# Reworked schedule for the last two batches: four-bank score ring, paired score issue, new slots for the value products

A Trainium2 kernel in raw Bass, reviewed for correctness before it was run.

## The reference

~~~python
import numpy as np
import jax
import jax.numpy as jnp
def _softmax(x, axis=-1):
    return jax.nn.softmax(x, axis=axis)
def _gelu(x):
    return jax.nn.gelu(x, approximate=True)
def _silu(x):
    return jax.nn.silu(x)
def _sigmoid(x):
    return jax.nn.sigmoid(x)
def _layernorm(x, axis=-1, eps=1e-05):
    m = jnp.mean(x, axis=axis, keepdims=True)
    v = jnp.var(x, axis=axis, keepdims=True)
    return (x - m) / jnp.sqrt(v + eps)
def _scatter_add(tgt, idx, src, axis=0):
    return tgt.at[idx].add(src)
def _segment_sum(src, seg, n):
    return jax.ops.segment_sum(src, seg, n)
kernel_name = 'mk_xattn_seq_d1_seqx_r4_0bd340'
def setup_inputs(seed: int=0):
    np.random.seed(seed)
    _w = jnp.asarray
    def _rec_inputs():
        import jax
        import jax.numpy as jnp
        _rk = jax.random.key(seed)
        x = -0.0002928 + 1 * jax.random.normal(jax.random.fold_in(_rk, 1), (8, 112, 256), jnp.float32)
        _lenS = 112 - jax.random.randint(jax.random.fold_in(_rk, 7), (8,), 0, max(1, 112 // 4) + 1, jnp.int32)
        _lenS2 = 375 - jax.random.randint(jax.random.fold_in(_rk, 8), (8,), 0, max(1, 375 // 4) + 1, jnp.int32)
        _ctx_1024P = jax.random.normal(jax.random.fold_in(_rk, 11), (8, 16, 256), jnp.float32)
        _ctx_1024c = jax.random.dirichlet(jax.random.fold_in(_rk, 511), 0.3 * jnp.ones((16,), jnp.float32), (8, 375))
        _ctx_1024t = jnp.einsum('bsk,bkd->bsd', _ctx_1024c, _ctx_1024P)
        _ctx_1024t = _ctx_1024t * jax.lax.rsqrt(jnp.mean(jnp.square(_ctx_1024t)) + 1e-12) * 0.953939
        ctx_1024 = -1.39393e-06 + 0.999914 * (_ctx_1024t + 0.3 * jax.random.normal(jax.random.fold_in(_rk, 611), (8, 375, 256), jnp.float32))
        return (x, ctx_1024)
    x, ctx_1024 = _rec_inputs()
    def _L0_xattn_setup():
        import jax, jax.numpy as jnp
        import numpy as np
        D_MODEL = 256
        N_HEADS = 16
        D_K = D_MODEL // N_HEADS
        LN_EPS = 1e-05
        def _attention(query, key_value, W_qkv, b_qkv, W_o, b_o, ln_gamma, ln_beta):
            B, Sq, _ = query.shape
            Skv = key_value.shape[1]
            Wq, Wk, Wv = (W_qkv[:D_MODEL], W_qkv[D_MODEL:2 * D_MODEL], W_qkv[2 * D_MODEL:])
            bq, bk, bv = (b_qkv[:D_MODEL], b_qkv[D_MODEL:2 * D_MODEL], b_qkv[2 * D_MODEL:])
            Q = (query @ Wq.T + bq).reshape(B, Sq, N_HEADS, D_K).transpose(0, 2, 1, 3)
            K = (key_value @ Wk.T + bk).reshape(B, Skv, N_HEADS, D_K).transpose(0, 2, 1, 3)
            V = (key_value @ Wv.T + bv).reshape(B, Skv, N_HEADS, D_K).transpose(0, 2, 1, 3)
            scores = jnp.einsum('bhqd,bhkd->bhqk', Q.astype(jnp.float32), K.astype(jnp.float32))
            scores = scores / np.sqrt(D_K)
            attn = jax.nn.softmax(scores, axis=-1)
            context = jnp.einsum('bhqk,bhkd->bhqd', attn, V.astype(jnp.float32)).astype(query.dtype)
            context = context.transpose(0, 2, 1, 3).reshape(B, Sq, D_MODEL)
            output = context @ W_o.T + b_o
            x = output + query
            mu = jnp.mean(x, axis=-1, keepdims=True)
            var = jnp.mean(jnp.square(x - mu), axis=-1, keepdims=True)
            return (x - mu) / jnp.sqrt(var + LN_EPS) * ln_gamma + ln_beta
        key = jax.random.key(seed)
        ks = jax.random.split(key, 8)
        B, Sq, Skv = (2, 512, 512)
        scale = 1.0 / np.sqrt(D_MODEL)
        return {'query': jax.random.normal(ks[0], (B, Sq, D_MODEL), dtype=jnp.float32), 'key_value': jax.random.normal(ks[1], (B, Skv, D_MODEL), dtype=jnp.float32), 'W_qkv': jax.random.normal(ks[2], (3 * D_MODEL, D_MODEL), dtype=jnp.float32) * scale, 'b_qkv': jax.random.normal(ks[3], (3 * D_MODEL,), dtype=jnp.float32) * 0.01, 'W_o': jax.random.normal(ks[4], (D_MODEL, D_MODEL), dtype=jnp.float32) * scale, 'b_o': jax.random.normal(ks[5], (D_MODEL,), dtype=jnp.float32) * 0.01, 'ln_gamma': jnp.ones((D_MODEL,), dtype=jnp.float32), 'ln_beta': jnp.zeros((D_MODEL,), dtype=jnp.float32)}
    _L0_xattn_all = _L0_xattn_setup()
    _L0_xattn_in = {k: v for k, v in _L0_xattn_all.items() if k in ('W_qkv', 'b_qkv', 'W_o', 'b_o', 'ln_gamma', 'ln_beta')}
    del _L0_xattn_all
    return {'x': x, 'ctx_1024': ctx_1024, 'L0_xattn_W_qkv': _L0_xattn_in['W_qkv'], 'L0_xattn_b_qkv': _L0_xattn_in['b_qkv'], 'L0_xattn_W_o': _L0_xattn_in['W_o'], 'L0_xattn_b_o': _L0_xattn_in['b_o'], 'L0_xattn_ln_gamma': _L0_xattn_in['ln_gamma'], 'L0_xattn_ln_beta': _L0_xattn_in['ln_beta']}
def reference(x, ctx_1024, L0_xattn_W_qkv, L0_xattn_b_qkv, L0_xattn_W_o, L0_xattn_b_o, L0_xattn_ln_gamma, L0_xattn_ln_beta):
    import jax
    import jax.numpy as jnp
    def _L0_xattn_ref(query, key_value, W_qkv, b_qkv, W_o, b_o, ln_gamma, ln_beta):
        import jax, jax.numpy as jnp
        import numpy as np
        D_MODEL = 256
        N_HEADS = 16
        D_K = D_MODEL // N_HEADS
        LN_EPS = 1e-05
        def _attention(query, key_value, W_qkv, b_qkv, W_o, b_o, ln_gamma, ln_beta):
            B, Sq, _ = query.shape
            Skv = key_value.shape[1]
            Wq, Wk, Wv = (W_qkv[:D_MODEL], W_qkv[D_MODEL:2 * D_MODEL], W_qkv[2 * D_MODEL:])
            bq, bk, bv = (b_qkv[:D_MODEL], b_qkv[D_MODEL:2 * D_MODEL], b_qkv[2 * D_MODEL:])
            Q = (query @ Wq.T + bq).reshape(B, Sq, N_HEADS, D_K).transpose(0, 2, 1, 3)
            K = (key_value @ Wk.T + bk).reshape(B, Skv, N_HEADS, D_K).transpose(0, 2, 1, 3)
            V = (key_value @ Wv.T + bv).reshape(B, Skv, N_HEADS, D_K).transpose(0, 2, 1, 3)
            scores = jnp.einsum('bhqd,bhkd->bhqk', Q.astype(jnp.float32), K.astype(jnp.float32))
            scores = scores / np.sqrt(D_K)
            attn = jax.nn.softmax(scores, axis=-1)
            context = jnp.einsum('bhqk,bhkd->bhqd', attn, V.astype(jnp.float32)).astype(query.dtype)
            context = context.transpose(0, 2, 1, 3).reshape(B, Sq, D_MODEL)
            output = context @ W_o.T + b_o
            x = output + query
            mu = jnp.mean(x, axis=-1, keepdims=True)
            var = jnp.mean(jnp.square(x - mu), axis=-1, keepdims=True)
            return (x - mu) / jnp.sqrt(var + LN_EPS) * ln_gamma + ln_beta
        return _attention(query, key_value, W_qkv, b_qkv, W_o, b_o, ln_gamma, ln_beta)
    x = _L0_xattn_ref(x, ctx_1024, L0_xattn_W_qkv, L0_xattn_b_qkv, L0_xattn_W_o, L0_xattn_b_o, L0_xattn_ln_gamma, L0_xattn_ln_beta)
    return x
_drawn_inputs = setup_inputs
def setup_inputs(seed=0):
    import zlib
    import numpy as np
    out = dict(_drawn_inputs(seed))
    spreads = {'L0_xattn_ln_gamma': (1.0, 0.2), 'L0_xattn_ln_beta': (0.0, 0.1)}
    factors = {'L0_xattn_b_qkv': 6.502, 'L0_xattn_b_o': 6.178}
    for name, (base, spread) in spreads.items():
        noise = np.random.default_rng([zlib.crc32(name.encode()), seed]).standard_normal(out[name].shape)
        drawn = base * np.exp(spread * noise) if base else spread * noise
        out[name] = jnp.asarray(drawn.astype(out[name].dtype))
    for name, factor in factors.items():
        out[name] = (out[name] * factor).astype(out[name].dtype)
    return out
~~~

## The kernel before

This version passed the check below.

Parts that the change does not touch are left out, as marked.

~~~python
from contextlib import ExitStack
import numpy as np
import concourse.bass as bass
from concourse import mybir
F32 = mybir.dt.float32
F32R = mybir.dt.float32r
ACT = mybir.ActivationFunctionType
ALU = mybir.AluOpType
AX_X = mybir.AxisListType.X
B, Q, KV, D, H, DK = 8, 112, 375, 256, 16, 16
EPS = 1e-5
PART = 128
EC = D // PART
NC = 3
KC = KV // NC
KVP = KV + 1
NP = H // 2
NG = H // 4
UNITS = NG * NC
GB = 3
VW = DK + 1
SIDES = 2 * DK
KROW = NP * KVP
Q_STACKS = ((0, 1), (1, 3), (3, 6), (6, B))
NQ = len(Q_STACKS)
HP = NP // 2
SPREAD = PART // SIDES
PRODUCTS = ((0, 0), (0, 1), (1, 0))
AHEAD, V_AHEAD = 3, 2
VR = V_AHEAD + 1
PR = 3 * NC
MR = 3
U_OUT, U_OT, U_BIAS, U_Q, U_CONTEXT = 0, 6, 0, 11, 5
U_K = ((9, 11), (8, 10))
U_V = (2, 3, 4)
HALF = UNITS // 2
NORM_WITH = {3: 0, 4: 1, 5: 2, 6: 3, 7: 5}
U_MT = (8, 7, 6, 6, 6, 6, 5)
EARLY_HEADS = 16
EARLY_JOBS = {1: ("Q", 1, 0), 3: ("Q", 1, 1), 5: ("V", 1, 0), 7: ("V", 1, 1), 9: ("MT", 0, 0), 10: ("V", 1, 2),
              13: ("K", 2, 0), 15: ("K", 2, 1)}
FIRST_JOBS = {1: (("MT", 0, 1),), 5: (("Q", 2, 0),), 6: (("Q", 2, 1),)}
# ... lines 43 to 64 left out
JOBS = (M0_JOBS, M1_JOBS, S0_JOBS, S1_JOBS)
HEADS = (2, 2, 2, 1, 2, 1, 1, 1, 2, 1, 1, 1)
FIRST_HEADS = ((2, 2, 2, 2, 2, 2, 2, 2, 1, 1, 1, 1), (2, 2, 2, 2, 2, 2, 1, 1, 1, 1, 1, 1))
MAX_HEADS = []
for _n in range(B * UNITS):
    _h = MAX_HEADS[-1].stop if MAX_HEADS else EARLY_HEADS
    _i, _u = divmod(_n, UNITS)
    MAX_HEADS.append(range(_h, min(B * H, _h + (FIRST_HEADS[_i] if _i < len(FIRST_HEADS) else HEADS)[_u])))
assert MAX_HEADS[-1].stop == B * H
def build(nc, x_nat, xT, ctxT, wT, woT, b_cols, bv_cols, b_o, gamma, beta, out):
    ctx = ExitStack()
    with ctx:
        def sb(name, shape, dt=F32):
            return ctx.enter_context(nc.sbuf_tensor(name, shape, dt))
        def sem(name):
            return ctx.enter_context(nc.semaphore(name))
# ... lines 81 to 96 left out
        x_hl = (q_stack[3][:, :, :, :, :].rearrange("p s a b q -> p (s a b q)")[:, 0:2 * EC * B * Q]
                .rearrange("p (s e n) -> p s e n", s=2, e=EC))
        v_sb = [sb(f"v_sb{i}", [PART, NC, H, VW]) for i in range(VR)]
        ident = sb("ident", [PART, PART])
        bqk = sb("bqk", [PART, 4])
# ... lines 102 to 105 left out
        mx = [sb(f"mx{i}", [Q, 2, NP]) for i in range(2)]
        shift = [sb(f"shift{i}", [2 * NP, 2, Q], F32R) for i in range(2)]
        o_raw = [sb(f"o_raw{i}", [PART, NG * Q]) for i in range(2)]
        bv_rows = o_raw[1][:, 0:EC * Q].rearrange("p (e q) -> p e q", e=EC)
        shift_half = [sb(f"shift_half{t}", [NP, 2, Q], F32R) for t in range(2)]
        rden = sb("rden", [Q, H, 1])
        o_norm = [sb(f"o_norm{i}", [Q, H, DK]) for i in range(2)]
        o_normT = [sb(f"o_normT{i}", [PART, EC, Q]) for i in range(2)]
        z = [sb(f"z{i}", [Q, D]) for i in range(2)]
        stats = sb("stats", [Q, 6])
        mv = [sb(f"mv{i}", [Q, 2]) for i in range(2)]
        var_eps = sb("var_eps", [Q, 1])
        minus_half = sb("minus_half", [Q, 1])
        rstd = sb("rstd", [Q, 1])
        yo = [sb(f"yo{i}", [Q, D]) for i in range(2)]
        def bank(name):
            return ctx.enter_context(nc.psum_tensor(name, [PART, 512], F32))
        st_bank = [bank(f"st_bank{i}") for i in range(2)]
        mx_bank = [bank(f"mx_bank{i}") for i in range(MR)]
        pv_bank = bank("pv_bank")
        m_bank = [bank(f"m_bank{i}") for i in range(2)] + st_bank
        bqk_in, bv_in, const_in, xb_in = sem("bqk_in"), sem("bv_in"), sem("const_in"), sem("xb_in")
        w_in = [sem(f"w_in{k}") for k in range(3)]
        x_in = [sem(f"x_in{g}") for g in range(NQ)]
        c_in = [sem(f"c_in{i}") for i in range(2)]
        q_in = [[sem(f"q_in{k}_{side}") for side in range(2)] for k in range(NQ)]
        k_in = [[sem(f"k_in{i}_{t}") for t in range(2)] for i in range(3)]
        shift_in = [sem(f"shift_in{i}") for i in range(2)]
        half_in = [sem(f"half_in{t}") for t in range(2)]
        stored = [sem(f"stored{i}") for i in range(2)]
        w_hi, w_lo, wv_lo, x_hi, x_lo = sem("w_hi"), sem("w_lo"), sem("wv_lo"), sem("x_hi"), sem("x_lo")
        c_hi, c_lo, c_pad = sem("c_hi"), sem("c_lo"), sem("c_pad")
        ident_clear, ident_ready = sem("ident_clear"), sem("ident_ready")
        pv_clear = sem("pv_clear")
        k_ones = [sem(f"k_ones{i}") for i in range(3)]
        q_clear = [sem(f"q_clear{k}") for k in range(NQ)]
        v_ones, bv_ready = sem("v_ones"), sem("bv_ready")
        m_full = [sem(f"m_full{i}") for i in range(len(JOBS))]
        q_hi, q_lo, k_hi, k_lo = sem("q_hi"), sem("q_lo"), sem("k_hi"), sem("k_lo")
        k_taken = sem("k_taken")
        v_ready = sem("v_ready")
        max_full, max_read = sem("max_full"), sem("max_read")
        shift_hi, shift_ready = sem("shift_hi"), sem("shift_ready")
        st_full, exp_done, pv_done = sem("st_full"), sem("exp_done"), sem("pv_done")
        o_raw_ready, rden_ready = sem("o_raw_ready"), sem("rden_ready")
        o_norm_ready, o_normT_ready = sem("o_norm_ready"), sem("o_normT_ready")
        bias_ready, xb_ready = sem("bias_ready"), sem("xb_ready")
        z_ready, stats_ready, mv_ready = sem("z_ready"), sem("stats_ready"), sem("mv_ready")
        half_ready, var_ready = sem("half_ready"), sem("var_ready")
        last_taken = [sem(f"last_taken{k}") for k in range(3)]
        last_norm, half_normT = sem("last_norm"), sem("half_normT")
        last_scaled, last_ready = sem("last_scaled"), sem("last_ready")
        rstd_ready, y_ready, y_scaled, yo_ready = sem("rstd_ready"), sem("y_ready"), sem("y_scaled"), sem("yo_ready")
        W_ORDER = (1, 0, 2)
        WIDE = UNITS * (B - 2) + 4
        LATE = WIDE + 2
        SINGLE = UNITS * (B - 1) + NC
        wide_ring = st_bank + mx_bank[0:2]
        LAST = (slice(0, 2), slice(2, 3), slice(3, 4))
        def pv_of(b, g):
            return pv_bank if b < B - 1 or g != NG // 2 else mx_bank[2]
        def take_last(copy, k):
            at = slice(LAST[k].start * Q, LAST[k].stop * Q)
            copy(o_raw[(B - 1) % 2][:, at], pv_of(B - 1, LAST[k].start)[:, at]).then_inc(last_taken[k], 1)
        def st_of(n):
            return st_bank[n % 2] if n < WIDE else wide_ring[(n - WIDE) % len(wide_ring)]
        WARM = 4
        def q_stack_of(b):
            return [b0 <= b < b1 for b0, b1 in Q_STACKS].index(True)
        def m_job(*job):
            m = [job in jobs for jobs in JOBS].index(True)
            return m, JOBS[m].index(job)
        last_read = {
            "Q": lambda k, t: (q_lo, 2 * k + t + 1),
            "K": lambda b, t: (k_lo, 2 * b + t + 1) if b < AHEAD else (k_taken, 2 * (b - AHEAD) + t + 1),
            "V": lambda b, n: (v_ready, 2 * b + n + 1),
            "BIAS": lambda: (bias_ready, 1),
            "MT": lambda b, *half: ((o_normT_ready, NORM_WITH[b] + 1) if b in NORM_WITH else
                                    (shift_ready, half[0] + 1 if b == 0 else b + 2)),
            "OT": lambda b: (o_norm_ready, b + 1),
            "ONT": lambda b: (o_normT_ready, b + 1),
            "OUT": lambda b: (z_ready, b + 1),
            "OT_LAST": lambda k: (last_norm, k + 1),
            "ONT_HALF": lambda k: (half_normT, k + 1),
        }
        def wait_full(eng, *job):
            m, n = m_job(*job)
            eng.wait_ge(m_full[m], n + 1)
            return m_bank[m]
        def q_pair(a):
            return 2 * (a % HP) + a // HP
        def q_parts(k):
            return q_first if k == 0 else q_hl
        def q_width(k):
            return (Q_STACKS[k][1] - Q_STACKS[k][0]) * Q
        def q_rows(k):
            return slice(Q_STACKS[k][0] * Q, Q_STACKS[k][1] * Q)
        def stack_q(queue, k, side):
            n = Q_STACKS[k][1] - Q_STACKS[k][0]
            queue.wait_ge(q_hi, 2 * k + 2)
            queue.wait_ge(q_lo, 2 * k + 2)
            queue.wait_ge(q_clear[k], 1)
            for slot, part in enumerate((0, 0, 1)):
                first = SPREAD * DK * side + slot
                to = q_stack[k][first:first + SPREAD * (DK - 1) + 1:SPREAD, side, :, :, :]
                at = 64 * side
                queue.dma_start(
                    to.rearrange("d a b q -> d a (b q)").bitcast(F32),
                    q_parts(k)[at:at + 64, part, :, 0:n, :].rearrange("r t b q -> r t (b q)").bitcast(F32)
                ).then_inc(q_in[k][side], 16)
        def stack_shift_half(queue, t, part):
            row = SPREAD * (part + 1) - 1
            to = q_stack[0][row:row + 1, :, :, 0, :].rearrange("p s a q -> p (s a) q")
# ... lines 219 to 222 left out
        def _(sp):
# ... lines 224 to 243 left out
            def stack_k(b, t):
                sp.wait_ge(k_hi, 2 * b + t + 1)
                sp.wait_ge(k_lo, 2 * b + t + 1)
                if b >= 3:
                    sp.wait_ge(st_full, UNITS * (b - 2))
                else:
                    sp.wait_ge(k_ones[b], 1)
                for slot, part in enumerate((0, 1, 0)):
# ... lines 252 to 256 left out
            def store(b):
                if b < B - 1:
                    sp.wait_ge(yo_ready, b + 1)
                else:
                    sp.wait_ge(last_ready, 1)
                sp.dma_start(out[b], yo[b % 2][:, :]).then_inc(stored[b % 2], 16)
# ... lines 263 to 283 left out
            for i in range(B):
# ... lines 285 to 291 left out
                if i in (0, 3):
                    for side in range(2):
                        stack_q(sp, 2 if i == 0 else 3, side)
                if i >= 3:
                    store(i - 3)
# ... lines 297 to 397 left out
        def _(act):
# ... lines 399 to 409 left out
            def context_hi(b):
                act.wait_ge(c_in[b % 2], 16 * (b // 2 + 1))
                if b < 2:
                    act.wait_ge(c_pad, b + 1)
                else:
                    wait_full(act, "V", b - 2, 1)
                nc.scalar.copy(c_hl[b % 2][:, 0, :, :], c_raw[b % 2][:, :, :]).then_inc(c_hi, 1)
# ... lines 417 to 441 left out
            def v_part(b, n):
                src = wait_full(act, "V", b, n)
                if b >= VR:
                    act.wait_ge(pv_done, NG * (b - VR + 1))
                else:
                    act.wait_ge(v_ones, b + 1)
                c0, chunks = (0, 2) if n == 0 else (2, 1)
                nc.scalar.copy(v_sb[b % VR][0:KC, c0:c0 + chunks, :, 0:DK],
                               src[0:KC, 0:chunks * D].rearrange("p (c h d) -> p c h d", c=chunks, h=H)
# ... lines 451 to 461 left out
            context_hi(1)
            for n in range(2):
                v_part(0, n)
            x_hi_part(1)
            for t in range(2):
                k_hi_part(1, t)
            context_hi(2)
            for t in range(2):
                q_hi_part(1, t)
            v_part(1, 0)
            for k in range(2, NQ):
                x_hi_part(k)
            act.wait_ge(shift_hi, 1)
            stack_shift_half(act, 0, 0)
            v_part(1, 1)
            for t in range(2):
                k_hi_part(2, t)
            context_hi(3)
            act.wait_ge(w_lo, 2)
            act.wait_ge(wv_lo, 1)
            def take_o(b):
                act.wait_ge(pv_done, NG * (b + 1))
                if b == 1:
                    wait_full(act, "BIAS")
                if b >= 2:
                    m, n = m_job("OT", b - 2)
                    act.wait_ge(m_full[m], n + 1)
                nc.scalar.copy(o_raw[b % 2][:, :], pv_bank[:, 0:NG * Q]).then_inc(o_raw_ready, 1)
            def take_first_half():
                act.wait_ge(pv_done, NG * (B - 1) + LAST[0].stop)
                wait_full(act, "OT", B - 3)
                take_last(nc.scalar.copy, 0)
            def take_half_t(k):
                src = wait_full(act, "ONT_HALF", k)
                nc.scalar.copy(o_normT[(B - 1) % 2][:, k, :], src[:, 0:Q]).then_inc(half_normT, 1)
            def take_o_norm_t(b, *job):
                src = wait_full(act, *job)
                if job[0] == "MT":
                    act.wait_ge(shift_ready, job[1] + 2)
                nc.scalar.copy(o_normT[b % 2][:, :, :],
                               src[:, 0:EC * Q].rearrange("p (k q) -> p k q", k=EC)).then_inc(o_normT_ready, 1)
            for i in range(B):
                for u in range(UNITS):
                    n = UNITS * i + u
                    act.wait_ge(st_full, n + 1)
                    if n >= PR:
                        act.wait_ge(pv_done, (n - PR) // NC + 1)
                    nc.scalar.activation(
                        p_tile[0:KC, n % PR, :, :],
                        st_of(n)[0:KC, 0:4 * Q].rearrange("p (j q) -> p j q", j=4),
                        ACT.Exp, scale=float(DK) ** -0.5).then_inc(exp_done, 1)
                    if u == 1 and i == 0:
                        act.wait_ge(shift_ready, 2)
                        for part in range(2):
                            stack_shift_half(act, 1, part)
                    if u == (1 if i < B - 1 else 2) and i >= 1:
                        take_o(i - 1)
                    if i + V_AHEAD < B and u in U_V[1:]:
                        v_part(i + V_AHEAD, u - U_V[1])
                    if i == 0 and u in (5, 6):
                        q_hi_part(2, u - 5)
                    if i + AHEAD < B and u in U_K[min(i, 1)]:
                        take_k(i + AHEAD, U_K[min(i, 1)].index(u))
                    if u == U_Q and i in (1, 2):
                        q_hi_part(3, i - 1)
                    if u == U_CONTEXT and i + AHEAD + 1 < B:
                        context_hi(i + AHEAD + 1)
                    if i + 1 < B and u == min(U_MT[i] + 1, UNITS - 1):
                        if i + 1 in NORM_WITH:
                            take_o_norm_t(NORM_WITH[i + 1], "MT", i + 1)
                    if u == 3 and i == 6:
                        take_o_norm_t(4, "ONT", 4)
                    if u == 6 and i == B - 1:
                        take_o_norm_t(B - 2, "ONT", B - 2)
                    if u == 9 and i == B - 1:
                        take_first_half()
            act.wait_ge(pv_done, NG * B)
            take_last(nc.scalar.copy, 2)
            take_half_t(0)
            take_half_t(1)
        @block.vector
        def _(dve):
            for i in range(2):
                nc.vector.memset(c_raw[i][:, :, KV:KVP], 0.0).then_inc(c_pad, 1)
            nc.vector.memset(v_sb[0][:, :, :, :], 1.0).then_inc(v_ones, 1)
            nc.vector.memset(pv_bank[:, :], 0.0).then_inc(pv_clear, 1)
            def x_lo_part(k):
                dve.wait_ge(x_hi, k + 1)
                at = q_rows(k)
                nc.vector.tensor_tensor(x_hl[:, 1, :, at], x_raw[:, :, at], x_hl[:, 0, :, at].bitcast(F32),
                                        op=ALU.subtract).then_inc(x_lo, 1)
            def w_lo_part(k):
                dve.wait_ge(w_hi, W_ORDER.index(k) + 1)
                at = slice(k * D, (k + 1) * D)
                nc.vector.tensor_tensor(w_hl[1][:, :, at], w_raw[:, :, at], w_hl[0][:, :, at].bitcast(F32),
                                        op=ALU.subtract).then_inc(w_lo, 1)
            def context_lo(b):
                dve.wait_ge(c_hi, b + 1)
                nc.vector.tensor_tensor(c_hl[b % 2][:, 1, :, :], c_raw[b % 2][:, :, :],
                                        c_hl[b % 2][:, 0, :, :].bitcast(F32), op=ALU.subtract).then_inc(c_lo, 1)
            def q_lo_part(k, t):
                m, _ = m_job("Q", k, t)
                dve.wait_ge(q_hi, 2 * k + t + 1)
                n = Q_STACKS[k][1] - Q_STACKS[k][0]
                nc.vector.scalar_tensor_tensor(
                    out=q_parts(k)[:, 1, t, 0:n, :],
                    in0=m_bank[m][:, 0:q_width(k)].rearrange("p (b q) -> p b q", b=n),
                    scalar=bqk[:, t:t + 1], in1=q_parts(k)[:, 0, t, 0:n, :].bitcast(F32),
                    op0=ALU.add, op1=ALU.subtract).then_inc(q_lo, 1)
            def k_lo_part(b, t):
                m, _ = m_job("K", b, t)
# ... lines 573 to 595 left out
            def head_max(n):
                b, h = n // H, n % H
                dve.wait_ge(max_full, n + 1)
                nc.vector.tensor_reduce(mx[b % 2][:, h % 2, q_pair(h // 2):q_pair(h // 2) + 1], mx_bank[n % MR][0:Q, 0:KV],
                                        axis=AX_X, op=ALU.max, negate=True).then_inc(max_read, 1)
            def split_shift(src, to, n):
# ... lines 602 to 642 left out
            for i in range(B):
                for u in range(UNITS):
                    heads = MAX_HEADS[UNITS * i + u]
                    for n in heads[:1]:
                        head_max(n)
# ... lines 648 to 659 left out
                    if u == U_OUT + 1 and i >= 3:
                        layer_norm(i - 3 if i < B - 1 else B - 3)
                    if i + 1 < B and u == U_MT[i]:
                        take_shift(i + 1)
# ... lines 664 to 673 left out
                    if u == 8 and i == B - 2:
                        dve.wait_ge(max_read, B * H)
                        nc.vector.memset(mx_bank[2][:, :], 0.0).then_inc(pv_clear, 1)
                    for n in heads[1:]:
                        head_max(n)
            def normalise_last(k):
# ... lines 680 to 684 left out
                nc.vector.tensor_tensor(o_norm[(B - 1) % 2][:, at, :], src[:, :, 0:DK],
                                        rden[:, at, :].to_broadcast([Q, 4 * n, DK]), op=ALU.mult
                                        ).then_inc(last_norm, 1)
            dve.wait_ge(pv_done, NG * (B - 1) + LAST[1].stop)
            wait_full(dve, "OT", B - 3)
            take_last(nc.vector.tensor_copy, 1)
# ... lines 691 to 710 left out
        def _(pe):
# ... lines 712 to 718 left out
            def project(dst, lhs, rhs, hi, rhs_lo, lhs_lo):
                for k, ((a, c), parts) in enumerate(zip(PRODUCTS, (hi, (rhs_lo,), (lhs_lo,)))):
                    for semaphore, count in parts:
                        pe.wait_ge(semaphore, count)
                    for e in range(EC):
                        last = nc.tensor.matmul(dst, lhs(a, e), rhs(c, e), start=(k + e == 0),
                                                stop=(k == len(PRODUCTS) - 1 and e == EC - 1))
                return last
            def w_split(k):
                return W_ORDER.index(k) + 1
            def q_project(k, t):
                dst, full = claim("Q", k, t)
                project(dst[:, 0:q_width(k)], lambda a, e: w_hl[a][:, e, t * PART:(t + 1) * PART],
                        lambda a, e: x_hl[:, a, e, q_rows(k)],
                        ((x_hi, k + 1), (w_hi, w_split(0))), (x_lo, k + 1), (w_lo, w_split(0))).then_inc(full, 1)
            def k_project(b, t):
                dst, full = claim("K", b, t)
                project(dst[:, 0:KVP], lambda a, e: w_hl[a][:, e, D + t * PART:D + (t + 1) * PART],
                        lambda a, e: c_hl[b % 2][:, a, e, :],
                        ((c_hi, b + 1), (w_hi, w_split(1))), (c_lo, b + 1), (w_lo, w_split(1))).then_inc(full, 1)
            def v_project(b, c):
                if c != 1:
                    claim("V", b, c // 2)
                m, _ = m_job("V", b, c // 2)
                last = project(m_bank[m][0:KC, (c % 2) * D:(c % 2 + 1) * D],
                               lambda a, e: c_hl[b % 2][:, a, e, c * KC:(c + 1) * KC],
                               lambda a, e: w_hl[a][:, e, 2 * D:3 * D],
                               ((c_hi, b + 1), (w_hi, w_split(2))), (wv_lo, 1), (c_lo, b + 1))
                if c != 0:
                    last.then_inc(m_full[m], 1)
            def scores_for_max(n):
                b, h = n // H, n % H
                if h % (H // 2) == 0:
                    pe.wait_ge(k_in[b % 3][h // (H // 2)], 48 * (b // 3 + 1))
                k = q_stack_of(b)
                if h < 2 and b == Q_STACKS[k][0]:
                    pe.wait_ge(q_in[k][h], 48)
                if n >= MR:
                    pe.wait_ge(max_read, n - MR + 1)
                side = h % 2
                nc.tensor.matmul(mx_bank[n % MR][0:Q, 0:KVP],
                                 q_stack[k][:, side, q_pair(h // 2), b - Q_STACKS[k][0], :],
                                 k_stack[b % 3][:, h // 2, :], start=True, stop=True).then_inc(max_full, 1)
            def transpose_max_half(t):
                dst, full = claim("MT", 0, t)
                pe.wait_ge(max_read, H // 2 * (t + 1))
                nc.tensor.transpose(dst[0:NP, 0:Q], mx[0][:, :, :].rearrange("q s a -> q (s a)")[:, t:2 * NP:2],
                                    ident[0:Q, 0:Q]).then_inc(full, 1)
            def transpose_max(b):
                dst, full = claim("MT", b)
                pe.wait_ge(max_read, H * (b + 1))
                if b in NORM_WITH:
                    norm_columns(dst, NORM_WITH[b])
                nc.tensor.transpose(dst[0:2 * NP, D:D + Q], mx[b % 2][:, :, :].rearrange("q s a -> q (s a)"),
                                    ident[0:Q, 0:Q]).then_inc(full, 1)
            def shifted_scores(i, u):
                n, g, c = UNITS * i + u, u // NC, u % NC
                qk = q_stack_of(i)
                if i == 0 and u % HALF == 0:
                    pe.wait_ge(half_in[u // HALF], 32)
                if i >= 1 and u == 0:
                    pe.wait_ge(shift_in[i % 2], 32 * ((i + 1) // 2))
                if n < WIDE + 2:
                    if n >= 2:
                        pe.wait_ge(exp_done, n - 1)
                elif n < WIDE + len(wide_ring):
                    pe.wait_ge(max_read, B * H)
                else:
                    pe.wait_ge(exp_done, n - len(wide_ring) + 1)
                for k in range(2):
                    last = nc.tensor.matmul(st_of(n)[0:KC, k * 2 * Q:(k + 1) * 2 * Q],
                                            k_stack[i % 3][:, 2 * g + k, c * KC:(c + 1) * KC],
                                            q_stack[qk][:, :, q_pair(2 * g + k), i - Q_STACKS[qk][0], :], start=True, stop=True)
                last.then_inc(st_full, 1)
            def values(b, g, chunks=range(NC)):
                pe.wait_ge(exp_done, UNITS * b + NC * g + chunks[-1] + 1)
                if g == 0 and chunks[0] == 0:
                    pe.wait_ge(v_ready, 2 * b + 2)
                    if b >= 1:
                        pe.wait_ge(o_raw_ready, b)
                if b == B - 1 and g == NG // 2:
                    pe.wait_ge(pv_clear, 2)
                if b == B - 1 and g == NG - 1:
                    pe.wait_ge(last_taken[0], 1)
                for c in chunks:
                    for j in range(4):
                        last = nc.tensor.matmul(pv_of(b, g)[32 * j:32 * j + VW, g * Q:(g + 1) * Q],
                                                v_sb[b % VR][0:KC, c, 4 * g + j, :],
                                                p_tile[0:KC, (UNITS * b + NC * g + c) % PR, j, :],
                                                start=(c == 0), stop=(c == NC - 1))
                if chunks[-1] == NC - 1:
                    last.then_inc(pv_done, 1)
            def transpose_o(b):
                dst, full = claim("OT", b)
                pe.wait_ge(o_raw_ready, b + 1)
                for g in range(NG):
                    last = nc.tensor.transpose(dst[0:Q, g * PART:(g + 1) * PART],
                                               o_raw[b % 2][:, g * Q:(g + 1) * Q], ident[:, :])
                last.then_inc(full, 1)
            def norm_columns(dst, b):
                pe.wait_ge(o_norm_ready, b + 1)
                flat = o_norm[b % 2][:, :, :].rearrange("q h d -> q (h d)")
                for k in range(EC):
                    last = nc.tensor.transpose(dst[:, k * Q:(k + 1) * Q], flat[:, k * PART:(k + 1) * PART],
                                               ident[0:Q, 0:Q])
                return last
            def transpose_o_norm(b):
                dst, full = claim("ONT", b)
                norm_columns(dst, b).then_inc(full, 1)
            def out_project(b):
                dst, full = claim("OUT", b)
                pe.wait_ge(o_normT_ready, b + 1)
                for k in range(EC):
                    last = nc.tensor.matmul(dst[0:Q, D:2 * D], o_normT[b % 2][:, k, :], wo[:, k, :],
                                            start=(k == 0), stop=(k == EC - 1))
                last.then_inc(full, 1)
            def transpose_last(k):
                dst, full = claim("OT_LAST", k)
                pe.wait_ge(last_taken[k], 1)
                if k == 1:
                    pe.wait_ge(exp_done, UNITS * B - 2)
                for g in range(LAST[k].start, LAST[k].stop):
                    at = (g - LAST[k].start) * PART
                    last = nc.tensor.transpose(dst[0:Q, at:at + PART], o_raw[(B - 1) % 2][:, g * Q:(g + 1) * Q],
                                               ident[:, :])
                last.then_inc(full, 1)
            def residual():
                dst, _ = claim("OUT", B - 1)
                pe.wait_ge(xb_ready, B)
                nc.tensor.matmul(dst[0:Q, D:2 * D], ident[0:Q, 0:Q], xb[:, B - 1, :], start=True, stop=False)
            def transpose_norm_half(k):
                dst, full = claim("ONT_HALF", k)
                pe.wait_ge(last_norm, (1, 3)[k])
                pe.wait_ge(exp_done, UNITS * B - 3)
                flat = o_norm[(B - 1) % 2][:, :, :].rearrange("q h d -> q (h d)")
                nc.tensor.transpose(dst[:, 0:Q], flat[:, k * PART:(k + 1) * PART], ident[0:Q, 0:Q]).then_inc(full, 1)
            def out_half(k):
                pe.wait_ge(half_normT, k + 1)
                m, _ = m_job("OUT", B - 1)
                last = nc.tensor.matmul(m_bank[m][0:Q, D:2 * D], o_normT[(B - 1) % 2][:, k, :], wo[:, k, :],
                                        start=False, stop=(k == 1))
                if k == 1:
                    last.then_inc(m_full[m], 1)
            def bias_of_values():
                pe.wait_ge(bv_ready, 1)
                dst, full = claim("BIAS")
                for e in range(EC):
                    last = nc.tensor.matmul(dst[0:Q, 0:D], bv_rows[:, e, :], wo[:, e, :], start=(e == 0),
                                            stop=(e == EC - 1))
                last.then_inc(full, 1)
            pe.wait_ge(v_ones, 1)
            flat = v_sb[0][:, :, :, :].rearrange("p c h d -> p (c h d)")
            for _ in range(WARM):
                nc.tensor.matmul(mx_bank[0][:, 0:256], flat[:, 0:PART], flat[:, 0:256], start=True, stop=True)
            for t in range(2):
                k_project(0, t)
            for t in range(2):
                q_project(0, t)
            for c in range(NC):
                v_project(0, c)
            for t in range(2):
                k_project(1, t)
            projects = {"K": k_project, "Q": q_project, "V": v_project, "MT": lambda b, t: transpose_max_half(t)}
            for n in range(EARLY_HEADS):
                scores_for_max(n)
                if n in EARLY_JOBS:
                    kind, *at = EARLY_JOBS[n]
                    if n == 9:
                        pe.wait_ge(ident_ready, 1)
                    projects[kind](*at)
            pe.wait_ge(v_ready, 4)
            pe.wait_ge(pv_clear, 1)
            for i in range(B):
                for u in range(UNITS):
                    n = UNITS * i + u
                    heads = MAX_HEADS[n]
                    shifted_scores(i, u)
                    if u == UNITS - 1 and i == B - 1:
                        residual()
                    for h in heads[:1]:
                        scores_for_max(h)
                    if i == B - 1 and u in (5, 8, 11):
                        values(i, u // NC - 1)
                    elif n >= SINGLE and u % NC == 1 + (n > LATE) and not (i == B - 1 and u > 2):
                        values(*divmod(n // NC - 1, NG))
                    elif n < SINGLE and u % HALF == 1 and n > 2:
                        for group in (n // NC - 2, n // NC - 1):
                            values(*divmod(group, NG))
                    if i == 0:
                        for kind, *at in FIRST_JOBS.get(u, ()):
                            projects[kind](*at)
                    if u == U_BIAS and i == 2:
                        bias_of_values()
                    if u == U_OUT and i >= 3:
                        out_project(i - 3 if i < B - 1 else B - 3)
                    if u == 2 and i == 6:
                        transpose_o_norm(4)
                    if u == 3 and i == 6:
                        transpose_o(5)
                    if u == 5 and i == 6:
                        out_project(4)
                    if i + 1 < B and u == U_MT[i]:
                        transpose_max(i + 1)
                    if u == U_OT and 1 <= i <= 5:
                        transpose_o(i - 1)
                    if u == 4 and i == B - 1:
                        transpose_o(B - 2)
                    if u == 6 and i == B - 1:
                        transpose_o_norm(B - 2)
                    if u == 8 and i == B - 1:
                        out_project(B - 2)
                    if u == UNITS - 1 and i == B - 1:
                        transpose_last(0)
                    if i + V_AHEAD < B and u in U_V:
                        v_project(i + V_AHEAD, U_V.index(u))
                    if i + AHEAD < B and u in U_K[min(i, 1)]:
                        k_project(i + AHEAD, U_K[min(i, 1)].index(u))
                    if u == U_Q and i in (1, 2):
                        q_project(3, i - 1)
                    for h in heads[1:]:
                        scores_for_max(h)
            values(B - 1, NG - 1, range(NC - 1))
            transpose_last(1)
            values(B - 1, NG - 1, range(NC - 1, NC))
            transpose_norm_half(0)
            transpose_last(2)
            out_half(0)
            transpose_norm_half(1)
            out_half(1)
def by_stack(a):
    rest = a.shape[1:]
    return a.reshape(2, 4, 2, DK, *rest).transpose(0, 2, 3, 1, *range(4, 4 + len(rest))).reshape(D, *rest)
def kernel(x, ctx_1024, L0_xattn_W_qkv, L0_xattn_b_qkv, L0_xattn_W_o, L0_xattn_b_o, L0_xattn_ln_gamma,
           L0_xattn_ln_beta):
    import concourse.bacc as bacc
    from concourse.bass_utils import run_bass_kernel_spmd
    x, ctx_1024, w, b, w_o = (np.asarray(a) for a in (x, ctx_1024, L0_xattn_W_qkv, L0_xattn_b_qkv, L0_xattn_W_o))
    w_rows = np.concatenate([by_stack(w[0:D]), by_stack(w[D:2 * D]), w[2 * D:]])
    b_qk = np.concatenate([by_stack(b[0:D]), by_stack(b[D:2 * D])])
    arrays = {
        "x_nat": x,
        "xT": x.reshape(B * Q, D).T,
        "ctxT": ctx_1024.transpose(2, 0, 1),
        "wT": w_rows.T,
        "woT": w_o.T,
        "b_cols": b_qk.reshape(4, PART).T,
        "bv_cols": b[2 * D:].reshape(EC, PART).T,
        "b_o": np.asarray(L0_xattn_b_o),
        "gamma": np.asarray(L0_xattn_ln_gamma),
        "beta": np.asarray(L0_xattn_ln_beta),
    }
    arrays = {name: np.ascontiguousarray(a) for name, a in arrays.items()}
    nc = bacc.Bacc("TRN2", target_bir_lowering=False, num_devices=1)
    args = [nc.dram_tensor(name, a.shape, mybir.dt.from_np(a.dtype), kind="ExternalInput").ap()
            for name, a in arrays.items()]
    out = nc.dram_tensor("out", (B, Q, D), F32, kind="ExternalOutput").ap()
    build(nc, *args, out)
    return run_bass_kernel_spmd(nc, [arrays], core_ids=[0]).results[0]["out"]
~~~

## The change

From unit `WIDE` on, the tensor engine issues shifted scores two units at a time, so that the exponentials always have a unit ready. The four-bank ring now begins with the two maximum banks, which are free once every head's maximum has been read, so the first pair need not wait for the two score banks. The value products of the last two batches move to explicit units in `PV_AT`. The residual product, the first tail transpose and the last `take_o` move one unit earlier to match.

~~~diff
--- before.py
+++ after.py
@@ -157,11 +157,11 @@
         last_scaled, last_ready = sem("last_scaled"), sem("last_ready")
         rstd_ready, y_ready, y_scaled, yo_ready = sem("rstd_ready"), sem("y_ready"), sem("y_scaled"), sem("yo_ready")
         W_ORDER = (1, 0, 2)
         WIDE = UNITS * (B - 2) + 4
-        LATE = WIDE + 2
-        SINGLE = UNITS * (B - 1) + NC
-        wide_ring = st_bank + mx_bank[0:2]
+        wide_ring = mx_bank[0:2] + st_bank
+        PV_AT = {WIDE: (B - 2, 0), WIDE + 4: (B - 2, 1), WIDE + 6: (B - 2, 2), WIDE + 8: (B - 2, 3),
+                 WIDE + 12: (B - 1, 0), WIDE + 16: (B - 1, 1), WIDE + 18: (B - 1, 2)}
         LAST = (slice(0, 2), slice(2, 3), slice(3, 4))
         def pv_of(b, g):
             return pv_bank if b < B - 1 or g != NG // 2 else mx_bank[2]
         def take_last(copy, k):
@@ -513,9 +513,9 @@
                     if u == 1 and i == 0:
                         act.wait_ge(shift_ready, 2)
                         for part in range(2):
                             stack_shift_half(act, 1, part)
-                    if u == (1 if i < B - 1 else 2) and i >= 1:
+                    if u == 1 and i >= 1:
                         take_o(i - 1)
                     if i + V_AHEAD < B and u in U_V[1:]:
                         v_part(i + V_AHEAD, u - U_V[1])
                     if i == 0 and u in (5, 6):
@@ -777,12 +777,12 @@
                 if i == 0 and u % HALF == 0:
                     pe.wait_ge(half_in[u // HALF], 32)
                 if i >= 1 and u == 0:
                     pe.wait_ge(shift_in[i % 2], 32 * ((i + 1) // 2))
-                if n < WIDE + 2:
+                if n < WIDE:
                     if n >= 2:
                         pe.wait_ge(exp_done, n - 1)
-                elif n < WIDE + len(wide_ring):
+                elif n < WIDE + 2:
                     pe.wait_ge(max_read, B * H)
                 else:
                     pe.wait_ge(exp_done, n - len(wide_ring) + 1)
                 for k in range(2):
@@ -891,18 +891,21 @@
             for i in range(B):
                 for u in range(UNITS):
                     n = UNITS * i + u
                     heads = MAX_HEADS[n]
-                    shifted_scores(i, u)
-                    if u == UNITS - 1 and i == B - 1:
+                    if n < WIDE:
+                        shifted_scores(i, u)
+                    elif u % 2 == 0:
+                        for v in (u, u + 1):
+                            shifted_scores(i, v)
+                    if u == UNITS - 2 and i == B - 1:
                         residual()
                     for h in heads[:1]:
                         scores_for_max(h)
-                    if i == B - 1 and u in (5, 8, 11):
-                        values(i, u // NC - 1)
-                    elif n >= SINGLE and u % NC == 1 + (n > LATE) and not (i == B - 1 and u > 2):
-                        values(*divmod(n // NC - 1, NG))
-                    elif n < SINGLE and u % HALF == 1 and n > 2:
+                    if n >= WIDE:
+                        if n in PV_AT:
+                            values(*PV_AT[n])
+                    elif u % HALF == 1 and n > 2:
                         for group in (n // NC - 2, n // NC - 1):
                             values(*divmod(group, NG))
                     if i == 0:
                         for kind, *at in FIRST_JOBS.get(u, ()):
@@ -926,9 +929,9 @@
                     if u == 6 and i == B - 1:
                         transpose_o_norm(B - 2)
                     if u == 8 and i == B - 1:
                         out_project(B - 2)
-                    if u == UNITS - 1 and i == B - 1:
+                    if u == UNITS - 2 and i == B - 1:
                         transpose_last(0)
                     if i + V_AHEAD < B and u in U_V:
                         v_project(i + V_AHEAD, U_V.index(u))
                     if i + AHEAD < B and u in U_K[min(i, 1)]:
~~~

## The check

The check is the build for the chip, then a run in the instruction-level simulator with its race detector on. The run must end, and the outputs must be finite and agree with the reference within bounds. The ways it can end:

A. it passes
B. a data race: two accesses to the same memory (SBUF, PSUM or DRAM) that nothing orders, a PSUM bank conflict among them
C. a semaphore race: a wait that different increments can meet, or an increment or clear that is not ordered with a wait and can change what the wait sees
D. deadlock or hang: instructions wait on each other for ever, whether the build finds the cycle, the simulator stops, or the run times out
E. NaN or inf turns up in an output or on the way
F. wrong values: finite, but they differ from the reference by more than the check allows
G. a read of memory that was never written or still holds another tile's data, or an access out of bounds
H. the build refuses the kernel: no space, an operand or instruction that the hardware rules do not allow, or a check of the builder such as low-precision accumulation
I. the chip stops the program with an error

## The review, before the run

Constants: `UNITS` = 12, `WIDE` = 76 (batch 6, u = 4), last unit 95. The new ring maps unit 76 to mx0, 77 to mx1, 78 to st0, 79 to st1, then repeats.

**Entering the ring.** Units 76 and 77 wait `max_read >= 128`. `MAX_HEADS` starts at 16 and reaches 36, 54, 71, 88, 105 and 122 after batches 0 to 5. Batch 6 adds two heads at each of u = 0, 1, 2, so head 127 is issued at unit 74. The wait at 76 can be met, and mx0 and mx1 are free then. Unit 78 waits `exp_done >= 75`; st0 was last used by unit 74. Unit 79 waits 76; st1 was last used by unit 75. From unit 80 each unit waits for the exponential four units back. Safe.

**Pairs.** 76/77 through 94/95 are each issued once, on even u. `st_full` still rises in unit order.

**Value products.** The old rule last fires at unit 73 with groups 22 and 23. `PV_AT` then gives 24 to 30, and the tail gives 31. None is lost or repeated.

**Probability ring.** `exp` of unit n needs `pv_done >= (n-9)//3+1`.
- Unit 81 needs 25, issued at 76.
- Unit 84 needs 26, issued at 80.
- Unit 87 needs 27, issued at 82.
- Unit 90 needs 28, issued at 84.
- Unit 93 needs 29, issued at 88.

In the other direction, `values(6, 3)` at 84 needs `exp_done` 84, and `values(7, 2)` at 94 needs 93. Neither closes a cycle.

**pv_bank.** `take_o(6)` at unit 85 waits `pv_done >= 28`, issued at 84. `values(7, 0)` waits `o_raw_ready >= 7`. `values(7, 3)` waits `last_taken[0]`. `values(7, 2)` writes `mx_bank[2]`, which lies outside the ring and is guarded by `pv_clear`. Safe.

**Shift and maximum transpose.** `transpose_max(7)` is issued at unit 77, before unit 84 waits on `shift_in`. Safe.

**The score banks as job banks.** This deserves the least trust. `m_bank = [...] + st_bank`, so jobs in `S0_JOBS` and `S1_JOBS` write st0 and st1. The score ring and the job list meet again in the tail. `claim` is not shown, but `last_read` lists only consumers of jobs, so the exponentials must be covered by explicit waits.

Those waits are unchanged: `pe.wait_ge(exp_done, UNITS * B - 2)` in `transpose_last(1)`, and `UNITS * B - 3` in `transpose_norm_half`. They are 94 and 93, meaning units 93 and 92 are finished. In the old ring those were exactly the last users of st1 and st0. This strongly indicates that `OT_LAST` 1 lives in st1 and `ONT_HALF` in st0.

With the ring rotated, unit 94 is in st0 and unit 95 in st1. The needed counts become 95 for st0 and 96 for st1.

- `transpose_norm_half` is rescued: the preceding `values(B - 1, NG - 1, range(NC - 1, NC))` waits `exp_done >= 96`.
- `transpose_last(1)` is not rescued. It follows `values(B - 1, NG - 1, range(NC - 1))`, which waits 84+9+1+1 = 95 and so covers only unit 94.
- Its other wait, `last_taken[1]`, comes from a vector copy behind `pv_done >= 31`. That group needs `exp_done` 93.

Nothing orders the transpose into `dst[0:Q, at:at + PART]` after ScalarE's read of st1 rows 0:125, columns 0:448 for unit 95. The addresses overlap. The Trainium skill's "PSUM — Partial Sum Buffer" page also makes a TensorE write beside a ScalarE read in one bank and quadrant a collision. Timing gives no shelter either: `exp` of unit 95 starts as `exp_done` reaches 95, which is also what releases the eight matmuls just before the transpose.

**Residual doubt.** The job tables are hidden. If `OT_LAST` 1 were in st0, the wait of 95 would cover it. Leftover uses of `LATE` or `SINGLE` in hidden lines are unlikely. Numerics and shapes are unchanged.

Chances: A 7%, B 85%, C 1%, D 2%, E 0.5%, F 2.5%, G 0.5%, H 1%, I 0.5%.

Forecast: B

## The result

The version failed with a data race.

~~~text
PsumBankConflict: PSUM bank conflict (core 0): PE WRITE(st_bank1) and the earlier Activation READ(st_bank1) both use PSUM bank 1, partitions 0-31, and nothing orders them: the earlier instruction is Activation instruction #181 and engine PE is only synchronized with Activation instructions through #180. Two engines may not access one 2048-byte PSUM bank within the same 32-partition quadrant at the same time, reads included and whether or not their bytes overlap (here partitions 0-124 on Activation and 0-111 on PE): the bank is one single-ported RAM per partition and the hardware does not arbitrate. On trn2 the NEFF runs to completion and NRT reports TRAINIUM_NC_ERROR_TYPE_PSUM_COLLISION (NRT_EXEC_COMPLETED_WITH_ERR, code 1004), a colliding read can return corrupted data and a colliding Activation or DVE write is mostly dropped; measured for every pairing of a PE write, an Activation read or write and a DVE read or write in one block, clean across quadrants and across banks. Order the two with a semaphore wait, or put them on different banks. (neuron-cc's scheduler fences such pairs, in a pass concourse does not run; Tile serializes the accesses to each PSUM bank.)
Prior Instruction I-949 : ACT Activation wait:S[pv_done]>=29 out=[dt.float32@pw_set+2240:[[4032, 125], [1, 448]]] in=[dt.float32@st_bank1_set:[[512, 125], [1, 448]], 0, 0.25, 0] func=ActivationFunctionType.Exp  update:S[exp_done]++1
Current Instruction I-3082 :  PE Matmult wait:S[exp_done]>=94 out=[dt.float32@st_bank1_set:[[512, 112], [1, 128]]] in=[dt.float32@ident_set:[[128, 128], [1, 128]], dt.float32@o_raw1_set+224:[[448, 128], [1, 112]]] start_tensor_calc=True stop_tensor_calc=True is_transpose=True tile_size=(128, 128) tile_position=(0, 0)  update:S[m_full3]++1
~~~

## The repair

A later version passed the same check. Against the failing version:

~~~diff
--- before.py
+++ after.py
@@ -54,21 +54,21 @@
     M0_JOBS.append(("MT", _i + 1))
     M1_JOBS.append(("OT", _i - 1))
     if _i + AHEAD < B:
         M0_JOBS.append(("K", _i + AHEAD, 0))
         M1_JOBS.append(("K", _i + AHEAD, 1))
     if _i in (1, 2):
         M0_JOBS.append(("Q", 3, _i - 1))
 M0_JOBS += [("OT", 5), ("MT", 7), ("OT", 6), ("OT_LAST", 0), ("OT_LAST", 2)]
 M1_JOBS += [("OUT", 3), ("ONT", 4), ("OUT", 4), ("OUT", 5), ("ONT", 6), ("OUT", 6), ("OUT", B - 1)]
-S0_JOBS += [("ONT_HALF", 0), ("ONT_HALF", 1)]
-S1_JOBS.append(("OT_LAST", 1))
-JOBS = (M0_JOBS, M1_JOBS, S0_JOBS, S1_JOBS)
+X0_JOBS = [("ONT_HALF", 0), ("ONT_HALF", 1)]
+X1_JOBS = [("OT_LAST", 1)]
+JOBS = (M0_JOBS, M1_JOBS, S0_JOBS, S1_JOBS, X0_JOBS, X1_JOBS)
 HEADS = (2, 2, 2, 1, 2, 1, 1, 1, 2, 1, 1, 1)
 FIRST_HEADS = ((2, 2, 2, 2, 2, 2, 2, 2, 1, 1, 1, 1), (2, 2, 2, 2, 2, 2, 1, 1, 1, 1, 1, 1))
 MAX_HEADS = []
 for _n in range(B * UNITS):
     _h = MAX_HEADS[-1].stop if MAX_HEADS else EARLY_HEADS
     _i, _u = divmod(_n, UNITS)
     MAX_HEADS.append(range(_h, min(B * H, _h + (FIRST_HEADS[_i] if _i < len(FIRST_HEADS) else HEADS)[_u])))
 assert MAX_HEADS[-1].stop == B * H
 def build(nc, x_nat, xT, ctxT, wT, woT, b_cols, bv_cols, b_o, gamma, beta, out):
@@ -117,19 +117,19 @@
         var_eps = sb("var_eps", [Q, 1])
         minus_half = sb("minus_half", [Q, 1])
         rstd = sb("rstd", [Q, 1])
         yo = [sb(f"yo{i}", [Q, D]) for i in range(2)]
         def bank(name):
             return ctx.enter_context(nc.psum_tensor(name, [PART, 512], F32))
         st_bank = [bank(f"st_bank{i}") for i in range(2)]
         mx_bank = [bank(f"mx_bank{i}") for i in range(MR)]
         pv_bank = bank("pv_bank")
-        m_bank = [bank(f"m_bank{i}") for i in range(2)] + st_bank
+        m_bank = [bank(f"m_bank{i}") for i in range(2)] + st_bank + mx_bank[0:2]
         bqk_in, bv_in, const_in, xb_in = sem("bqk_in"), sem("bv_in"), sem("const_in"), sem("xb_in")
         w_in = [sem(f"w_in{k}") for k in range(3)]
         x_in = [sem(f"x_in{g}") for g in range(NQ)]
         c_in = [sem(f"c_in{i}") for i in range(2)]
         q_in = [[sem(f"q_in{k}_{side}") for side in range(2)] for k in range(NQ)]
         k_in = [[sem(f"k_in{i}_{t}") for t in range(2)] for i in range(3)]
         shift_in = [sem(f"shift_in{i}") for i in range(2)]
         half_in = [sem(f"half_in{t}") for t in range(2)]
         stored = [sem(f"stored{i}") for i in range(2)]
~~~

## Which parts matter

Each of these was run through the same check:

- only the part of the repair at lines 63 to 65 (from `S0_JOBS += [("ONT_HALF", 0), ("ONT_HALF", 1)]`) of the failing version: was refused by the build ("IndexError: list index out of range /   line 397, in build: @block.scalar /   line 540, in _: take_half_t(0)")
- only the part of the repair at lines 126 to 126 (from `m_bank = [bank(f"m_bank{i}") for i in range(2)] + st_bank`) of the failing version: failed with a data race, as before

## Why

The race is between the last exponential, on ScalarE, and the transpose of the third value group, on TensorE. Both use `st_bank[1]`.

**How the banks meet.** The two score banks also serve as job banks, through `m_bank = [bank(f"m_bank{i}") for i in range(2)] + st_bank`. The repair prints the job lists: `S1_JOBS.append(("OT_LAST", 1))` puts that transpose in `m_bank[3]`, which is `st_bank[1]`. `S0_JOBS += [("ONT_HALF", 0), ("ONT_HALF", 1)]` puts the half transposes in `st_bank[0]`.

**What changed.** The ring was `st_bank + mx_bank[0:2]` and became `mx_bank[0:2] + st_bank`. With `WIDE` = 76, a unit's bank is entry `(n - 76) % 4`.

| Unit | Old bank | New bank | `exp_done` after it |
|---|---|---|---|
| 92 | st0 | mx0 | 93 |
| 93 | st1 | mx1 | 94 |
| 94 | mx0 | st0 | 95 |
| 95 | mx1 | st1 | 96 |

The waits before the tail jobs stayed as they were. `pe.wait_ge(exp_done, UNITS * B - 2)` in `transpose_last` asks for 94, the right count for st1 under the old ring. Under the new ring st1 needs 96.

**What the tensor engine had waited for.** In code order the tail runs `values(B - 1, NG - 1, range(NC - 1))`, which waits for `exp_done` of 84 + 9 + 1 + 1 = 95. Then comes `transpose_last(1)`, which waits for `last_taken[1]` and 94. The strongest of these reaches unit 94 and no further. The wait for 96 stands in the next call, `values(B - 1, NG - 1, range(NC - 1, NC))`, after the transpose.

**The message.** The earlier instruction writes at `pw_set+2240`. One slot is 4 × 112 = 448 elements, so this is slot 5 of 9. Among units 93 to 95, which wait for `pv_done` of 29, slot 5 is 95. The current instruction reads `o_raw1_set+224`, which is group 2, waits for 94 and increments `m_full3`. It is the transpose of `transpose_last(1)`. "Only synchronized with Activation instructions through #180" agrees with a wait that reaches unit 94 and not unit 95.

**The repair.** It moves three tail jobs, `ONT_HALF` 0 and 1 and `OT_LAST` 1, to new lists, `X0_JOBS` and `X1_JOBS`, and extends `m_bank` by `mx_bank[0:2]`. `OT_LAST` 1 now writes mx1, whose last ring user is unit 93, so 94 is enough. `ONT_HALF` writes mx0, whose last ring user is unit 92, so 93 is enough. The old waits fit their banks again, so this is a cure: the bank written is one whose last reader has finished. The transpose also need not wait for the last exponential.

Both parts are needed. The lists alone give `JOBS` six entries against four banks, and `take_half_t(0)` fails with the IndexError. The longer `m_bank` alone leaves every job on its old bank and fails as before. They were run as whole parts, so no run shows that moving `ONT_HALF` is needed.

The repaired version keeps `PV_AT`, the paired issue and the moved `take_o`, `residual` and `transpose_last(0)`, so none of these is the fault.

A smaller change would be to wait for `UNITS * B` in `transpose_last` when `k == 1`. It is not run, and it would hold the transpose behind the last exponential.

**Not settled.** No run tests `ONT_HALF` in st0 by itself. By the code it is ordered, because the wait for 96 comes before `transpose_norm_half(0)`. The body of `claim` is not shown.

## On a chip

It can do harm on a chip: the Trainium skill's page "PSUM — Partial Sum Buffer" says that a TensorE write and a ScalarE read in one bank and quadrant at the same time raise a collision error and mostly give the reader wrong data. The transpose also overwrites scores of unit 95 that the exponential may not have read yet, which the code shows from the overlapping rows and columns. Whether the two overlap in time on a chip was not run.

## The review in hindsight

The review was right, and it named the failing pair before the run: the transpose of `transpose_last(1)` against the exponential of unit 95 in st1. The step that decided it was to treat the unchanged counts as evidence. The waits for 94 and 93 were exactly the last users of st1 and st0 under the old ring, from which it inferred where the hidden jobs lived; the repair's job lists confirm that. It then recomputed which unit ends in which bank after the rotation, and checked two other waits ahead of the transpose (95 from the preceding `values`, 93 behind `last_taken[1]`) before calling it unordered. It also separated the half transposes, which the wait for 96 covers, from the one that fails. No flaw shows in the steps that the runs test.

## What to carry to other kernels

When the order of a ring of banks is rotated, list the last users of every bank again and compare them with each wait that guards a later use of that bank. A count such as `UNITS * B - 2` holds a bank mapping inside it, although it names no bank. Look for aliases too: a bank that belongs to two lists needs its handover checked in both. On PSUM the order must hold per bank and quadrant, for reads as well as writes.
